# Final phase: order and lag of the layernorm stages, timing of the residual loads, and the small statistics operations on the vector engine

A Trainium2 kernel in raw Bass, reviewed for correctness before it was run.

## The reference

~~~python
import numpy as np
import jax
import jax.numpy as jnp
def _softmax(x, axis=-1):
    return jax.nn.softmax(x, axis=axis)
def _gelu(x):
    return jax.nn.gelu(x, approximate=True)
def _silu(x):
    return jax.nn.silu(x)
def _sigmoid(x):
    return jax.nn.sigmoid(x)
def _layernorm(x, axis=-1, eps=1e-05):
    m = jnp.mean(x, axis=axis, keepdims=True)
    v = jnp.var(x, axis=axis, keepdims=True)
    return (x - m) / jnp.sqrt(v + eps)
def _scatter_add(tgt, idx, src, axis=0):
    return tgt.at[idx].add(src)
def _segment_sum(src, seg, n):
    return jax.ops.segment_sum(src, seg, n)
kernel_name = 'mk_seq_preln_d1_jaxref_r4_46ddff'
def setup_inputs(seed: int=0):
    np.random.seed(seed)
    _w = jnp.asarray
    def _L0_attn_setup():
        import jax, jax.numpy as jnp
        import numpy as np
        B, L, D, H = (1, 512, 256, 16)
        d = D // H
        def _forward(x, Wqkv_w, Wqkv_b, out_w, out_b, W_static, Lambda_raw, Gamma, gate_w1, gate_b1, gate_w2, gate_b2):
            Bb, Ll, Dm = x.shape
            Hh = Gamma.shape[0]
            dd = Dm // Hh
            scale = 1.0 / np.sqrt(dd)
            qkv = (x @ Wqkv_w + Wqkv_b).reshape(Bb, Ll, 3, Hh, dd)
            q = jnp.transpose(qkv[:, :, 0], (0, 2, 1, 3))
            k = jnp.transpose(qkv[:, :, 1], (0, 2, 1, 3))
            v = jnp.transpose(qkv[:, :, 2], (0, 2, 1, 3))
            scores = jnp.einsum('bhid,bhjd->bhij', q, k) * scale
            causal_mask = jnp.triu(jnp.full((Ll, Ll), -10000.0, dtype=scores.dtype), 1)
            attn = jax.nn.softmax(scores + causal_mask, axis=-1)
            y_softmax = jnp.einsum('bhij,bhjd->bhid', attn, v)
            retention = 1.0 - jax.nn.sigmoid(Lambda_raw)
            k_stp = k * scale
            def step(state, inp):
                q_t, k_t, v_t = inp
                hebbian = v_t[..., :, None] * k_t[..., None, :]
                state = retention * state + Gamma * hebbian
                y_t = jnp.einsum('bhij,bhj->bhi', W_static + state, q_t)
                return (state, y_t)
            state0 = jnp.zeros((Bb, Hh, dd, dd), x.dtype)
            qT = jnp.moveaxis(q, 2, 0)
            kT = jnp.moveaxis(k_stp, 2, 0)
            vT = jnp.moveaxis(v, 2, 0)
            _, ys = jax.lax.scan(step, state0, (qT, kT, vT))
            y_stp = jnp.moveaxis(ys, 0, 2)
            g = jax.nn.gelu(x @ gate_w1 + gate_b1, approximate=False)
            alpha = jax.nn.sigmoid(g @ gate_w2 + gate_b2)
            alpha = jnp.transpose(alpha, (0, 2, 1))[..., None]
            y = alpha * y_softmax + (1.0 - alpha) * y_stp
            y = jnp.transpose(y, (0, 2, 1, 3)).reshape(Bb, Ll, Dm)
            return y @ out_w + out_b
        key = jax.random.key(seed)
        ks = jax.random.split(key, 8)
        s = 1.0 / np.sqrt(D)
        return {'x': jax.random.normal(ks[0], (B, L, D), jnp.float32), 'Wqkv_w': jax.random.normal(ks[1], (D, 3 * D), jnp.float32) * s, 'Wqkv_b': jnp.zeros((3 * D,), jnp.float32), 'out_w': jax.random.normal(ks[2], (D, D), jnp.float32) * s, 'out_b': jnp.zeros((D,), jnp.float32), 'W_static': jnp.zeros((H, d, d), jnp.float32), 'Lambda_raw': jax.random.uniform(ks[3], (H, d, d), jnp.float32, -3.0, 3.0), 'Gamma': jax.random.uniform(ks[4], (H, d, d), jnp.float32, -0.5 / np.sqrt(d), 0.5 / np.sqrt(d)), 'gate_w1': jax.random.normal(ks[5], (D, D // 2), jnp.float32) * s, 'gate_b1': jnp.zeros((D // 2,), jnp.float32), 'gate_w2': jax.random.normal(ks[6], (D // 2, H), jnp.float32) * (1.0 / np.sqrt(D // 2)), 'gate_b2': jnp.zeros((H,), jnp.float32)}
    _L0_attn_in = _L0_attn_setup()
    def _L0_ffn_setup():
        import jax, jax.numpy as jnp
        import numpy as np
        FP8_MAX = 448.0
        def quant_fp8(x):
            amax = jnp.max(jnp.abs(x)).astype(jnp.float32)
            scale = jnp.minimum(FP8_MAX / jnp.maximum(amax, 1e-12), FP8_MAX)
            x_fp8 = jnp.clip(x * scale, -FP8_MAX, FP8_MAX).astype(jnp.float8_e4m3fn)
            return (x_fp8, 1.0 / scale)
        key = jax.random.key(seed)
        k1, k2, k3 = jax.random.split(key, 3)
        B, S, IN, OUT = (4, 2048, 256, 256)
        input = jax.random.normal(k1, (B, S, IN), dtype=jnp.float32)
        bound = 1.0 / np.sqrt(IN)
        weight = jax.random.uniform(k2, (OUT, IN), dtype=jnp.float32, minval=-bound, maxval=bound)
        bias = jax.random.uniform(k3, (OUT,), dtype=jnp.float32, minval=-bound, maxval=bound)
        return {'input': input, 'weight': weight, 'bias': bias}
    _L0_ffn_in = _L0_ffn_setup()
    _d = {'L0_attn_x': _L0_attn_in['x'], 'L0_attn_Wqkv_w': _L0_attn_in['Wqkv_w'], 'L0_attn_Wqkv_b': _L0_attn_in['Wqkv_b'], 'L0_attn_out_w': _L0_attn_in['out_w'], 'L0_attn_out_b': _L0_attn_in['out_b'], 'L0_attn_W_static': _L0_attn_in['W_static'], 'L0_attn_Lambda_raw': _L0_attn_in['Lambda_raw'], 'L0_attn_Gamma': _L0_attn_in['Gamma'], 'L0_attn_gate_w1': _L0_attn_in['gate_w1'], 'L0_attn_gate_b1': _L0_attn_in['gate_b1'], 'L0_attn_gate_w2': _L0_attn_in['gate_w2'], 'L0_attn_gate_b2': _L0_attn_in['gate_b2'], 'L0_ffn_weight': _L0_ffn_in['weight'], 'L0_ffn_bias': _L0_ffn_in['bias']}
    _x0 = _d['L0_attn_x']
    _d['L0_attn_x'] = jax.random.normal(jax.random.fold_in(jax.random.key(seed), 1), (1, 4096, 256), dtype=_x0.dtype)
    del _x0
    return _d
def reference(L0_attn_x, L0_attn_Wqkv_w, L0_attn_Wqkv_b, L0_attn_out_w, L0_attn_out_b, L0_attn_W_static, L0_attn_Lambda_raw, L0_attn_Gamma, L0_attn_gate_w1, L0_attn_gate_b1, L0_attn_gate_w2, L0_attn_gate_b2, L0_ffn_weight, L0_ffn_bias):
    def _L0_attn_ref(x, Wqkv_w, Wqkv_b, out_w, out_b, W_static, Lambda_raw, Gamma, gate_w1, gate_b1, gate_w2, gate_b2):
        import jax, jax.numpy as jnp
        import numpy as np
        B, L, D, H = (1, 512, 256, 16)
        d = D // H
        def _forward(x, Wqkv_w, Wqkv_b, out_w, out_b, W_static, Lambda_raw, Gamma, gate_w1, gate_b1, gate_w2, gate_b2):
            Bb, Ll, Dm = x.shape
            Hh = Gamma.shape[0]
            dd = Dm // Hh
            scale = 1.0 / np.sqrt(dd)
            qkv = (x @ Wqkv_w + Wqkv_b).reshape(Bb, Ll, 3, Hh, dd)
            q = jnp.transpose(qkv[:, :, 0], (0, 2, 1, 3))
            k = jnp.transpose(qkv[:, :, 1], (0, 2, 1, 3))
            v = jnp.transpose(qkv[:, :, 2], (0, 2, 1, 3))
            scores = jnp.einsum('bhid,bhjd->bhij', q, k) * scale
            causal_mask = jnp.triu(jnp.full((Ll, Ll), -10000.0, dtype=scores.dtype), 1)
            attn = jax.nn.softmax(scores + causal_mask, axis=-1)
            y_softmax = jnp.einsum('bhij,bhjd->bhid', attn, v)
            retention = 1.0 - jax.nn.sigmoid(Lambda_raw)
            k_stp = k * scale
            def step(state, inp):
                q_t, k_t, v_t = inp
                hebbian = v_t[..., :, None] * k_t[..., None, :]
                state = retention * state + Gamma * hebbian
                y_t = jnp.einsum('bhij,bhj->bhi', W_static + state, q_t)
                return (state, y_t)
            state0 = jnp.zeros((Bb, Hh, dd, dd), x.dtype)
            qT = jnp.moveaxis(q, 2, 0)
            kT = jnp.moveaxis(k_stp, 2, 0)
            vT = jnp.moveaxis(v, 2, 0)
            _, ys = jax.lax.scan(step, state0, (qT, kT, vT))
            y_stp = jnp.moveaxis(ys, 0, 2)
            g = jax.nn.gelu(x @ gate_w1 + gate_b1, approximate=False)
            alpha = jax.nn.sigmoid(g @ gate_w2 + gate_b2)
            alpha = jnp.transpose(alpha, (0, 2, 1))[..., None]
            y = alpha * y_softmax + (1.0 - alpha) * y_stp
            y = jnp.transpose(y, (0, 2, 1, 3)).reshape(Bb, Ll, Dm)
            return y @ out_w + out_b
        return _forward(x, Wqkv_w, Wqkv_b, out_w, out_b, W_static, Lambda_raw, Gamma, gate_w1, gate_b1, gate_w2, gate_b2)
    def _L0_ffn_ref(input, weight, bias):
        import jax, jax.numpy as jnp
        import numpy as np
        FP8_MAX = 448.0
        def quant_fp8(x):
            amax = jnp.max(jnp.abs(x)).astype(jnp.float32)
            scale = jnp.minimum(FP8_MAX / jnp.maximum(amax, 1e-12), FP8_MAX)
            x_fp8 = jnp.clip(x * scale, -FP8_MAX, FP8_MAX).astype(jnp.float8_e4m3fn)
            return (x_fp8, 1.0 / scale)
        prev_shape = input.shape
        x2d = input.reshape(-1, weight.shape[1])
        w_fp8, w_scale = quant_fp8(weight)
        x_fp8, x_scale = quant_fp8(x2d)
        acc = jnp.matmul(x_fp8.astype(jnp.float32), w_fp8.astype(jnp.float32).T)
        out2d = (acc * (x_scale * w_scale) + bias).astype(jnp.bfloat16)
        out = out2d.reshape(*prev_shape[:-1], weight.shape[0]).astype(input.dtype)
        return out
    x = L0_attn_x
    x = x + _L0_attn_ref(_layernorm(x, axis=-1), L0_attn_Wqkv_w, L0_attn_Wqkv_b, L0_attn_out_w, L0_attn_out_b, L0_attn_W_static, L0_attn_Lambda_raw, L0_attn_Gamma, L0_attn_gate_w1, L0_attn_gate_b1, L0_attn_gate_w2, L0_attn_gate_b2)
    x = x + _L0_ffn_ref(_layernorm(x, axis=-1), L0_ffn_weight, L0_ffn_bias)
    return x
_drawn_inputs = setup_inputs
def setup_inputs(seed=0):
    import zlib
    import numpy as np
    out = dict(_drawn_inputs(seed))
    spreads = {'L0_attn_Wqkv_b': (0.0, 0.1),
     'L0_attn_out_b': (0.0, 0.1),
     'L0_attn_W_static': (0.0, 0.1),
     'L0_attn_gate_b1': (0.0, 0.653),
     'L0_attn_gate_b2': (0.0, 0.567)}
    factors = {}
    for name, (base, spread) in spreads.items():
        noise = np.random.default_rng([zlib.crc32(name.encode()), seed]).standard_normal(out[name].shape)
        drawn = base * np.exp(spread * noise) if base else spread * noise
        out[name] = jnp.asarray(drawn.astype(out[name].dtype))
    for name, factor in factors.items():
        out[name] = (out[name] * factor).astype(out[name].dtype)
    return out
~~~

## The kernel before

This version passed the check below.

Parts that the change does not touch are left out, as marked.

~~~python
import struct
from contextlib import ExitStack
import concourse.bass as bass
from concourse import mybir
F32 = mybir.dt.float32
BF16 = mybir.dt.bfloat16
F16 = mybir.dt.float16
I32 = mybir.dt.int32
ALU = mybir.AluOpType
ACT = mybir.ActivationFunctionType
AX = mybir.AxisListType
P = 128
T, D, H = 4096, 256, 16
HD = D // H
CH = 512
NCH = T // CH
TPC = CH // P
NT = T // P
GH = 4
NG = H // GH
HALF = 2
HPH = H // HALF
GATE = D // 2
VW = 32
VN = HD + 1
SPLIT_Q = (0, 0, 1)
SPLIT_K = (0, 1, 0)
KS = len(SPLIT_Q) * HD
KR = KS + 2
SIDES = 2
SIDE = P // SIDES
PAIRS = GH // SIDES
GAIN = 64.0
SHIFT_UNIT = 2.0 ** 15
SHIFT_UNITS = struct.unpack("f", 2 * struct.pack("e", SHIFT_UNIT))[0]
X_GAIN = 2.0 ** 10
W_GAIN = 2.0 ** 13
SPLIT_PRODUCTS = ((0, 0), (0, 1), (1, 0))
SCALE = HD ** -0.5
SCORE_SCALE = SCALE / GAIN ** 2
MASKED = -10000.0 / SCORE_SCALE
EPS = 1e-5
# ... lines 43 to 45 left out
EXPONENT_BITS = 0x7F800000
ORDER = (3, 4, 5, 6, 7, 2, 1, 0)
FIRST = 5
FIRST_USERS = 3
LONG_END = 1 + max(s for s in range(NCH) if ORDER[s] >= FIRST)
KEY_TILES = tuple(TPC * (c + 1) for c in ORDER)
TILE_AT = tuple(sum(KEY_TILES[:s]) for s in range(NCH))
TILES = sum(KEY_TILES)
MAXES = tuple(GH * TPC * (c + 1) for c in ORDER)
MAX_AT = tuple(sum(MAXES[:s]) for s in range(NCH))
N_MAX = sum(MAXES)
ITEMS = [(s, n) for s in range(NCH) for n in range(MAXES[s])]
AHEAD = MAXES[0] + MAXES[1]
SHIFT_LEAD = 1
OUT_LEAD = 2
BLOCKS = CH // 4
PAIR = CH // 2
PLACES = 2
Q_PAD = CH + PLACES
UNITS = 64
SWEEP = 16
N_SWEEPS = UNITS // SWEEP
BATCH = 4
N_BATCHES = UNITS // BATCH
SWEEP_BATCHES = SWEEP // BATCH
BURST = 2 * BATCH
N_BURSTS = UNITS // BURST
SWEEP_BURSTS = SWEEP // BURST
STATES = 4
PERIOD = TILES // N_BATCHES
LAST_PERIOD = 8
SLOT_AT, V_AFTER, KQ_AFTER, LAG_AFTER = 4, 1, 1, 2
P_SLOTS = 3
V_LAG = 2
GATES_AT, PREFETCH_AT, PREFETCHED = 126, 130, 2
WHOLE = 2
S_BANKS = 3
M_BANKS = 4
O_BANK = S_BANKS + M_BANKS
O_SPARE, SPARE_FROM = S_BANKS, 5
PLAIN_TILE = "USSMMvSSMMw"
BURST_TILE = "USSMMRMMSSMMV"
SCAN_TILE = "USSRvSSMMw"
LAG_TILE = "USSMMVSSMMR"
ALL_BANKS = S_BANKS + M_BANKS
RING = 2 * BATCH
UNITS_PER_CHUNK = 7
STORES_PER_CHUNK = 16 * (3 + 2 + 1)
LOADS_PER_CHUNK = 16 * 2
N_SCALE = 6
N_WEIGHTS = 11
PAD = 1024
STACK_LOADS = SIDES * len(SPLIT_K)
SHIFTED = 16 * 2 * SIDES
FIRST_USE = {0: "first", 2: "long", 3: "rest"}
LOADS = {
# ... lines 102 to 114 left out
PAIRS_FIRST = MAXES[0] // SIDES
PAIRS_AT = {5: (3, 4, 5, 5), 6: (0, 0, 1, 2, 3, 4, 5), 7: (0, 0, 1, 2, 2, 3, 4, 4, 5)}
PROJ_BANK, FIRST_MAX_BANK, TAIL_MAX_BANK, ROWS_BANK = 2, 4, 0, 6
EARLY_PAIRS = {6: 1}
MAX_BANKS = (FIRST_MAX_BANK, TAIL_MAX_BANK)
EARLY = [name for name in LOADS if LOADS[name][2] < 0]
LATER = [name for name in LOADS if LOADS[name][2] >= 0]
# ... lines 122 to 130 left out
def recurrence_steps(last):
    period = LAST_PERIOD if last else PERIOD
    moves, slots = {}, {}
    def add(at, t, *step):
        at.setdefault(max(t, 0), []).append(step)
    for B in range(N_BATCHES):
        t = period * B + SLOT_AT
        if B % 2 == 1:
            add(slots, t, "burst", 0, B // 2)
        for k in range(BATCH):
            if not (last and B + 2 >= N_BATCHES):
                at, when = (slots, t) if B % 2 == 1 else (moves, t + 1 + k)
                add(at, when, "scale", 0, BATCH * (B + 2) + k)
            if not (last and B + 3 >= N_BATCHES):
                add(moves, t + V_AFTER + k, "v_load", 0, BATCH * (B + 3) + k)
        if not (last and B + 1 >= N_BATCHES):
            add(slots, t, "scan", 0, B + 1)
    if last:
        add(moves, GATES_AT, "gate_sums", 0, 0)
        add(moves, GATES_AT + 1, "gate_exp", 0, 0)
        add(moves, GATES_AT + 2, "gate_inverse", 0, 0)
        for n in range(PREFETCHED):
            add(moves, PREFETCH_AT, "prefetch", 0, n)
    for b in range(1, N_SWEEPS + (0 if last else 1)):
        add(moves, period * (SWEEP_BATCHES * b - 5) + SLOT_AT + KQ_AFTER, "kq_load", 0, b)
        add(slots, period * (SWEEP_BATCHES * b - 3) + SLOT_AT + LAG_AFTER, "lag", 0, b)
    return moves, slots
def first_steps():
    loads = [("load", 0, name, n) for name in EARLY for n in range(transfers(name))]
    steps = [("load_units", 0, 0)] + [x for x in loads if x[2] not in (f"q{ORDER[0]}", f"q{ORDER[1]}", "k_first")]
    release = None
    for s, n in ITEMS[:AHEAD]:
        if s > 0:
# ... lines 164 to 288 left out
FIRST_STEPS = first_steps()
# ... lines 290 to 293 left out
FIRST_TURNS, TURNS = turn_numbers(FIRST_STEPS), [turn_numbers(steps) for steps in STEPS]
TURNS_AT = [len(FIRST_TURNS) + sum(len(TURNS[n]) for n in range(group)) for group in range(NG)]
TURN_CREDIT = 2 * NCH
FIRST_LAGS = 1
STEP_LAGS = N_SWEEPS
FIRST_EMPTIED = emptied_before(FIRST_STEPS, {})[0]
# ... lines 300 to 303 left out
def preln_attention_ffn_kernel(nc, x, wqkv, bqkv, out_w, out_b, w_static, lam, gamma, gate_w1,
                               gate_b1, gate_w2, gate_b2, ffn_wt, ffn_b, out):
    ctx = ExitStack()
    with ctx:
        def sb(name, shape, dt=F32, where=ctx):
            return where.enter_context(nc.sbuf_tensor(name, shape, dt))
        def sem(name):
            return ctx.enter_context(nc.semaphore(name))
        PS = ctx.enter_context(nc.psum_tensor("PS", [P, 8, CH], F32))
        qk_parts = nc.dram_tensor("qk_parts", [2, 2 * D, T], F16).ap()
        qkv_t = nc.dram_tensor("qkv_t", [3 * D, T], F32).ap()
        v_rows = nc.dram_tensor("v_rows", [NG, P, NT, GH * VN], F32).ap()
        y_soft = nc.dram_tensor("y_soft", [T, D], F32).ap()
        y_stp_t = nc.dram_tensor("y_stp_t", [HALF, P, PAD + T], F32).ap()
# ... lines 318 to 344 left out
        stats_done, mv_done, rstd_done = sem("stats_done"), sem("mv_done"), sem("rstd_done")
        var_done, var2 = sem("var_done"), sem("var2")
        xn_ready = free_sem("xn_ready", 2)
        xnt_ready = free_sem("xnt_ready", 4)
# ... lines 349 to 378 left out
        carried, weighed = free_sem("carried", HALF * HD // BATCH), free_sem("weighed", 2 * BATCH)
        lag_products, lag_ready = sem("lag_products"), free_sem("lag_ready", 1)
        lag_emptied = free_sem("lag_emptied", STEP_LAGS)
        lag_weighted = free_sem("lag_weighted", 1)
        middle_scaled, middle_made = sem("middle_scaled"), free_sem("middle_made", 1)
        weights_peak = sem("weights_peak")
        gains_ready, weights_made = sem("gains_ready"), sem("weights_made")
        burst_done = free_sem("burst_done", 2)
        stp_stored = [free_sem(f"stp_stored{k}", 16) for k in range(2)]
        soft_loaded = [sem(f"soft_loaded{k}") for k in range(2)]
        x_again = [sem(f"x_again{k}") for k in range(2)]
        stp_turned, diff_made, diff_weighted = free_sem("stp_turned", 2), free_sem("diff_made", 2), sem("diff_weighted")
        xb_made, y_made, y_turned = free_sem("xb_made", 2), free_sem("y_made", 2), sem("y_turned")
        yt_evac, attn_ready, x1_made = free_sem("yt_evac", 2), free_sem("attn_ready", 2), free_sem("x1_made", 2)
        mean2, squares_made, rstd2, nmr2 = sem("mean2"), sem("squares_made"), sem("rstd2"), sem("nmr2")
        xn2_made, amax_made, amax_all = sem("xn2_made"), sem("amax_made"), sem("amax_all")
        scale_chain, peak_ready = sem("scale_chain"), sem("peak_ready")
        scaled_ahead, trial_made = sem("scaled_ahead"), sem("trial_made")
        scaled, exponent_done, magic_done = sem("scaled"), sem("exponent_done"), sem("magic_done")
        shifted, rounded, r_turned = sem("shifted"), free_sem("rounded", 2), free_sem("r_turned", 2)
        rt_evac, ffn_ready = free_sem("rt_evac", 2), free_sem("ffn_ready", 2)
        ffn_biased, ffn_turned, out_made = free_sem("ffn_biased", 2), free_sem("ffn_turned", 2), free_sem("out_made", 2)
        out_stored = [free_sem(f"out_stored{k}", 16) for k in range(2)]
        early = ctx.enter_context(ExitStack())
        Q_st = sb("Q_st", [P, NCH, PAIRS, CH], F16, where=early)
        K_first = sb("K_first", [P, PAIRS, FIRST * CH], F16, where=early)
        decay_x = sb("decay_x", [P, HALF * SWEEP_BATCHES, BATCH * (BLOCKS + 1)], where=early)
        sum_e = sb("sum_e", [P, HALF, HD, PLACES, VW], where=early)
        lag_sum = sb("lag_sum", [P, HALF, P], where=early)
        pmax = sb("pmax", [P, 2, GH * TPC, NCH], where=early)
        neg_max = sb("neg_max", [P, 2, GH * TPC], where=early)
# ... lines 410 to 416 left out
        def load_mixed(sp, n):
            sp.dma_start(soft[:, n % 2], soft_rows[:, ORDER[n]:ORDER[n] + 1]).then_inc(soft_loaded[n % 2], 16)
            sp.dma_start(stp[:, n % 2], y_stp_t[:, :, PAD + ORDER[n] * CH:PAD + (ORDER[n] + 1) * CH]
                         .rearrange("f p t -> p f t")).then_inc(soft_loaded[n % 2], 16)
        def load_residual(sp, n):
            sp.dma_start(xres[:, n % 2], x_rows[:, ORDER[n]:ORDER[n] + 1]).then_inc(x_again[n % 2], 16)
        pro = ExitStack()
        with pro:
# ... lines 425 to 448 left out
            rstd = sb("rstd", [P, TPC], where=pro)
            var_eps = sb("var_eps", [P, TPC], where=pro)
            xn_t = sb("xn_t", [P, 2, 2, HALF, CH], F16, where=pro)
            w_parts = sb("w_parts", [P, 2, HALF, 3 * D], F16, where=pro)
# ... lines 453 to 463 left out
            with nc.Block() as block:
# ... lines 465 to 536 left out
                def _(pool):
                    def power(c1):
                        pool.wait_ge(var_done, c1)
                        pool.tensor_tensor(rstd[:, :], var_eps[:, :], neg_half[:, :], ALU.pow).then_inc(rstd_done, 1)
                    def low_half(c):
                        pool.wait_ge(high_done, c + 1)
# ... lines 543 to 695 left out
                def _(act):
# ... lines 697 to 699 left out
                    for dst, src in [
# ... lines 701 to 709 left out
                        act.dma_start(dst, src).then_inc(weights_loaded, 16)
                    def columns(it, par):
                        for c in range(HALF):
                            act.wait_ge(xnt_ready, it * 4 + par * 2 + c + 5)
# ... lines 714 to 771 left out
                def _(dve):
                    def moments(it, par):
# ... lines 774 to 784 left out
                        dve.wait_ge(mv_done, c1)
                        dve.tensor_scalar(var_eps[:, :], mv[:, :, 1], EPS, None, ALU.add).then_inc(var_done, 1)
                    def normalise(it, par):
                        dve.wait_ge(rstd_done, it * 2 + par + 1)
                        dve.wait_ge(xnt_ready, it * 4 + par * 2 + 2)
# ... lines 790 to 819 left out
                    dve.wait_ge(peak_found, 3)
                    dve.tensor_scalar(w_unit[:, 0:1], w_unit[:, 2:3], 1e-30, None, ALU.max).then_inc(unit_ready, 1)
                    dve.wait_ge(unit_ready, 1)
                    dve.tensor_scalar(w_unit[:, 1:2].bitcast(I32), w_unit[:, 0:1].bitcast(I32), EXPONENT_BITS, None,
# ... lines 824 to 826 left out
                    dve.wait_ge(peak_found, 4)
                    dve.tensor_scalar(w_unit[:, 2:3], w_unit[:, 0:1], W_GAIN, None, ALU.mult).then_inc(unit_ready, 1)
                    dve.tensor_scalar(w_unit[:, 3:4], w_unit[:, 1:2], 1.0 / (W_GAIN * X_GAIN), None, ALU.mult)\
                        .then_inc(unit_ready, 1)
# ... lines 831 to 836 left out
                    dve.wait_ge(scales_ready, 3)
                    dve.tensor_scalar(bounds[:, :], bounds[:, :], 1e-30, None, ALU.max).then_inc(scales_ready, 1)
                    dve.wait_ge(scales_ready, 4)
                    dve.reciprocal(ratio[:, :], bounds[:, 0:HALF]).then_inc(scales_ready, 1)
# ... lines 841 to 847 left out
                    dve.wait_ge(bounds_ready, 4)
                    dve.tensor_scalar(chan_scale[:, 0:HALF], ratio[:, :], GAIN, None, ALU.mult).then_inc(bounds_ready, 1)
                    dve.reciprocal(chan_scale[:, HALF:4], ratio[:, :]).then_inc(bounds_ready, 1)
                    dve.wait_ge(bounds_ready, 6)
# ... lines 852 to 855 left out
                    dve.wait_ge(unit_ready, 4)
                    dve.tensor_scalar(chan_gain[:, :], chan_scale[:, :], w_unit[:, 3:4], None, ALU.mult).then_inc(scales_ready, 1)
                    low_weights(w_parts[:, 1, :, 2 * D:3 * D], wqkv_sb[:, :, 2 * D:3 * D], w_parts[:, 0, :, 2 * D:3 * D], 2)
                    low_weights(w1_parts[:, 1], w1_sb[:, :, :], w1_parts[:, 0], 3)
# ... lines 860 to 949 left out
        with att:
# ... lines 951 to 969 left out
            with nc.Block() as block:
# ... lines 971 to 1076 left out
                def _(pool):
                    def columns(B):
                        first = (B // SWEEP_BATCHES % HALF) * HD + B % SWEEP_BATCHES * BATCH
                        return slice(first, first + BATCH)
# ... lines 1081 to 1098 left out
                    def block_sums(g, B):
                        n1 = g * N_BATCHES + B + 1
                        own = sums[:, B % 2]
                        for k in range(0, BATCH, 2):
                            slot = BATCH * (B % 2) + k
                            pool.wait_ge(u_scaled, g * UNITS + BATCH * B + k + 2)
                            pool.tensor_tensor(pairs[:, B % 2, k:k + 2], pairs[:, B % 2, k:k + 2],
                                               v_exp[:, slot:slot + 2, 1:CH:2], ALU.add).then_inc(pair_made, 1)
                        pool.wait_ge(carried, n1)
                        pool.sem_inc(beats, 1)
                        pool.tensor_copy(own[:, :, 0], carry[:, columns(B)]).then_inc(sums_made, 1)
                        pool.wait_ge(pair_made, n1 * 2)
                        pool.sem_inc(beats, 1)
                        pool.tensor_tensor(own[:, :, 1:], pairs[:, B % 2, :, 0:PAIR:2],
                                           decay[:, 1, columns(B)].unsqueeze(2).broadcast_to([P, BATCH, BLOCKS]), ALU.mult)\
                            .then_inc(quad_scaled, 1)
                        pool.wait_ge(quad_scaled, n1)
                        pool.tensor_tensor(own[:, :, 1:], own[:, :, 1:], pairs[:, B % 2, :, 1:PAIR:2], ALU.add)\
                            .then_inc(sums_made, 1)
                    def weigh(g, B):
                        n1 = g * N_BATCHES + B + 1
                        own = odd[:, B % 2]
                        whole, middle = own[:, :, 0:2 * BLOCKS:2], own[:, :, 1:2 * BLOCKS:2]
                        pool.wait_ge(scanned, n1)
                        pool.sem_inc(beats, 1)
                        pool.tensor_copy(carry[:, columns(B)], own[:, :, 2 * BLOCKS]).then_inc(carried, 1)
                        pool.tensor_tensor(middle, whole,
                                           decay[:, 1, columns(B)].unsqueeze(2).broadcast_to([P, BATCH, BLOCKS]), ALU.mult)\
                            .then_inc(middle_scaled, 1)
                        pool.wait_ge(middle_scaled, n1)
                        pool.tensor_tensor(middle, middle, pairs[:, B % 2, :, 0:PAIR:2], ALU.add).then_inc(middle_made, 1)
                        pool.wait_ge(burst_done, g * N_BURSTS + B // 2 + 1)
                        pool.wait_ge(middle_made, n1 + 1)
                        q = q_rows[:, B // SWEEP_BATCHES % 2].rearrange("p (c e) -> p c e", e=PLACES)
                        for k in range(BATCH):
                            pool.tensor_tensor(state[:, B % STATES, k].rearrange("p (c e) -> p c e", e=PLACES),
                                               own[:, k, 0:PAIR + 1].unsqueeze(2).broadcast_to([P, PAIR + 1, PLACES]), q,
                                               ALU.mult).then_inc(weighed, 1)
                    def group_batches(g, last):
# ... lines 1138 to 1163 left out
                def _(pe):
# ... lines 1165 to 1187 left out
                    def wait_emptied(group, before, turns_before):
                        if before is None:
                            return
                        kind, n = before
# ... lines 1192 to 1241 left out
                    def burst(g, n, bank):
# ... lines 1243 to 1257 left out
                        for k in range(BATCH):
                            for e, q in groups:
                                own = state[:, (2 * n + q) % STATES, k]
                                mm = pe.matmul(rows(e, q), sum_e[:, half, first + q * BATCH + k, e, :],
                                               own[:, 1 + e:1 + e + PLACES * (PAIR - 1) + 1:PLACES],
                                               start=False, stop=(k == BATCH - 1))
                        mm.then_inc(burst_done, 1)
# ... lines 1265 to 1300 left out
                def _(act):
                    def walk(group, steps):
                        for step in steps:
# ... lines 1304 to 1311 left out
                            elif kind == "scale":
                                col = (s // SWEEP % HALF) * HD + s % SWEEP
                                B = s // BATCH
# ... lines 1315 to 1340 left out
                def _(dve):
                    def walk(group, steps):
                        for step in steps:
# ... lines 1344 to 1358 left out
                            elif kind == "shift_split":
                                dve.wait_ge(shift_turned, g * NCH + s + 1)
                                dve.wait_ge(shift_loaded[s % 2], g * (SHIFTED * NCH // 2) + SHIFTED * (s // 2 + 1))
                                turned = PS[0:GH * TPC, step[3], 0:P]
                                dve.tensor_scalar(shift[:, s % 2, 0, :], turned, 1.0 / SHIFT_UNIT, None, ALU.mult)\
                                    .then_inc(shift_high, 1)
                                dve.wait_ge(shift_high, g * NCH + s + 1)
# ... lines 1366 to 1378 left out
                            elif kind == "gate_sums":
                                dve.tensor_tensor(z[:, :, :], z[:, :, :], b2_sb[:, :].unsqueeze(1).broadcast_to([P, NT, H]), ALU.add)\
                                    .then_inc(gate_chain, 1)
                            elif kind == "gate_inverse":
                                dve.wait_ge(gate_exp, 1)
                                dve.tensor_scalar(alpha[:, :, :], alpha[:, :, :], 1.0, None, ALU.add).then_inc(gate_chain, 1)
                                dve.wait_ge(gate_chain, 2)
                                dve.reciprocal(alpha[:, :, :], alpha[:, :, :]).then_inc(gate_chain, 1)
                            elif kind == "scan":
# ... lines 1388 to 1390 left out
                                dve.tensor_tensor_scan(odd[:, s % 2].rearrange("p u (x e) -> p (u x) e", e=2)[:, :, 0],
                                                       decay_x[:, s % (HALF * SWEEP_BATCHES), :],
                                                       sums[:, s % 2].rearrange("p u x -> p (u x)"), 0.0, ALU.mult, ALU.add)\
                                    .then_inc(scanned, 1)
                    dve.sem_inc(begun, 1)
                    dve.memset(PS[:, O_BANK, :], 0.0).then_inc(ones_ready, 1)
                    walk(0, FIRST_STEPS)
                    for group in range(NG):
                        walk(group, STEPS[group])
        fin = ExitStack()
        with fin:
            x1 = sb("x1", [P, NT, D], where=fin)
            xn2 = sb("xn2", [P, NT, D], where=fin)
            xb = sb("xb", [P, 2, TPC, D], where=fin)
            diff = sb("diff", [P, 2, TPC, D], where=fin)
            y = sb("y", [P, 2, TPC, D], where=fin)
            y_t = sb("y_t", [P, 2, HALF, CH], where=fin)
            sums_x = sb("sums_x", [P, 2 * TPC], where=fin)
            squares = sb("squares", [P, 2 * TPC], where=fin)
            rstd = sb("rstd2", [P, 2 * TPC], where=fin)
            var_eps = sb("var_eps2", [P, 2 * TPC], where=fin)
            neg_mean = sb("neg_mean", [P, 2 * TPC], where=fin)
            nmr = sb("nmr2", [P, 2 * TPC], where=fin)
            amax = sb("amax", [P, NCH], where=fin)
            small = sb("small", [P, 8], where=fin)
            trial = sb("trial", [P, TPC], where=fin)
            peaks = sb("peaks", [P, P], where=fin)
            scl = sb("scl", [P, 2, TPC * D], where=fin)
            magic = sb("magic", [P, 2, TPC * D], where=fin)
            moved = sb("moved", [P, 2, TPC * D], where=fin)
            r_bf = sb("r_bf", [P, 2, TPC, D], BF16, where=fin)
            r_t = sb("r_t", [P, 2, HALF, CH], BF16, where=fin)
            ffn_t = sb("ffn_t", [P, 2, HALF, CH], BF16, where=fin)
            o_f = sb("o_f", [P, 2, TPC, D], where=fin)
            out_rows = out.rearrange("(n b p e) d -> p n b (e d)", p=P, b=2, e=PLACES)
            def tiles(it, par):
                return bass.ds(it * (2 * TPC) + par * TPC, TPC)
            def unrolled(*stages):
                for k in range(NCH + max(lag for lag, _ in stages)):
                    for lag, stage in stages:
# ... lines 1431 to 1438 left out
                            stage(it + (par - lag) // 2, (par - lag) % 2)
                for k in range(peeled):
                    step(k // 2, k % 2, False)
                with engine.Fori(peeled // 2, NCH // 2) as it:
                    step(it, 0, True)
                    step(it, 1, True)
                for k in range(NCH, NCH + depth):
                    step(k // 2, k % 2, False)
            with nc.Block() as block:
                @block.sync
                def _(sp):
                    for n in range(PREFETCHED, NCH):
                        sp.wait_ge(diff_made, n + 1)
                        sp.wait_ge(stp_turned, n + 1)
                        load_mixed(sp, n)
                        sp.wait_ge(xb_made, n + 1)
                        load_residual(sp, n)
                    for n in range(NCH):
                        sp.wait_ge(out_made, n + 3)
                        sp.dma_start(out_rows[:, ORDER[n]:ORDER[n] + 1], o_f[:, n % 2]).then_inc(out_stored[n % 2], 16)
                    for par in range(2):
                        sp.wait_ge(out_stored[par], 16 * (NCH // 2 + 1))
                @block.gpsimd
                def _(pool):
                    def weigh(it, par):
                        pool.wait_ge(gate_chain, 3)
                        pool.wait_ge(diff_made, it * 2 + par + 3)
                        pool.tensor_tensor(diff[:, par].rearrange("p j (h v) -> p j h v", h=H),
                                           diff[:, par].rearrange("p j (h v) -> p j h v", h=H),
                                           alpha[:, ORDER[it * 2 + par] * TPC:(ORDER[it * 2 + par] + 1) * TPC, :].unsqueeze(3).broadcast_to([P, TPC, H, HD]),
                                           ALU.mult).then_inc(diff_weighted, 1)
                    def power(it, par):
                        pool.wait_ge(var2, it * 2 + par + 1)
                        own = slice(par * TPC, (par + 1) * TPC)
                        pool.tensor_tensor(rstd[:, own], var_eps[:, own], neg_half[:, :], ALU.pow).then_inc(rstd2, 1)
                        pool.wait_ge(rstd2, it * 2 + par + 1)
                        pool.tensor_tensor(nmr[:, own], neg_mean[:, own], rstd[:, own], ALU.mult).then_inc(nmr2, 1)
                    def residual(it, par):
                        pool.wait_ge(x_again[par], it * 16 + 16)
                        pool.wait_ge(x1_made, it * 2 + par + 1)
                        pool.tensor_tensor(xb[:, par], xres[:, par],
                                           outb_sb[:, :].unsqueeze(1).broadcast_to([P, TPC, D]), ALU.add)\
                            .then_inc(xb_made, 1)
                    unrolled((0, weigh), (1, residual), (3, power))
                    pool.tensor_scalar(trial[:, :], neg_half[:, :], neg_half[:, 0:1], FP8_MAX, ALU.mult, ALU.min)\
                        .then_inc(trial_made, 1)
# ... lines 1485 to 1550 left out
                def _(act):
                    def columns(it, par):
                        act.wait_ge(y_turned, it * 2 + par + 1)
                        act.wait_ge(attn_ready, it * 2 + par + 1)
                        for c in range(HALF):
                            act.activation(y_t[:, par, c, :], PS[:, 4 + c, :], ACT.Identity).then_inc(yt_evac, 1)
                    def deviate(it, par):
                        act.wait_ge(mean2, it * 2 + par + 1)
                        for j in range(TPC):
                            n = par * TPC + j
                            row = bass.ds(it * (2 * TPC) + par * TPC + j, 1)
                            ins = act.activation(xn2[:, row, :], x1[:, row, :], ACT.Square,
                                                 bias=neg_mean[:, n:n + 1], accum_out=squares[:, n:n + 1])
                        ins.then_inc(squares_made, 1)
                    def normalise(it, par):
                        act.wait_ge(nmr2, it * 2 + par + 1)
                        for j in range(TPC):
                            row = bass.ds(it * (2 * TPC) + par * TPC + j, 1)
                            ins = act.activation(xn2[:, row, :], x1[:, row, :], ACT.Identity,
                                                 bias=nmr[:, par * TPC + j:par * TPC + j + 1],
                                                 scale=rstd[:, par * TPC + j:par * TPC + j + 1])
                        ins.then_inc(xn2_made, 1)
                    unrolled((1, columns), (3, normalise), (2, deviate))
                    def rounded_columns(it, par):
                        act.wait_ge(r_turned, it * 2 + par + 3)
                        act.wait_ge(ffn_ready, it * 2 + par + 1)
                        act.activation(r_t[:, par].rearrange("p c t -> p (c t)"), PS[:, par, :].bitcast(BF16),
                                       ACT.Identity).then_inc(rt_evac, 1)
                    def dequantise(it, par):
                        act.wait_ge(ffn_ready, it * 2 + par + 3)
                        act.wait_ge(ffn_turned, it * 2 + par + 1)
                        for f in range(HALF):
                            ins = act.activation(ffn_t[:, par, f, :], PS[:, 2 + 2 * par + f, :], ACT.Identity,
                                                 bias=ffnb_sb[:, f:f + 1], scale=small[:, 6:7])
                        ins.then_inc(ffn_biased, 1)
                    act.wait_ge(scale_chain, N_SCALE)
                    pipeline(act, (0, rounded_columns), (0, dequantise))
                @block.vector
                def _(dve):
                    def by_head(rows):
                        return rows.rearrange("p j (h i) -> p j h i", h=HPH)
                    def recurrence(par, half):
                        return PS[:, 2 * par + half, :].rearrange("p (j i h) -> p j h i", j=TPC, i=HD)
                    def difference(it, par):
                        dve.wait_ge(stp_turned, it * 2 + par + 3)
                        for f in range(HALF):
                            cols = slice(f * P, (f + 1) * P)
                            ins = dve.tensor_tensor(by_head(diff[:, par, :, cols]), recurrence(par, f),
                                                    by_head(soft[:, par, :, cols]), ALU.subtract)
                        ins.then_inc(diff_made, 1)
                    def merge(it, par):
                        dve.wait_ge(diff_weighted, it * 2 + par + 1)
                        for f in range(HALF):
                            cols = slice(f * P, (f + 1) * P)
                            ins = dve.tensor_tensor(by_head(y[:, par, :, cols]), recurrence(par, f),
                                                    by_head(diff[:, par, :, cols]), ALU.subtract)
                        ins.then_inc(y_made, 1)
                    def add_attention(it, par):
                        dve.wait_ge(attn_ready, it * 2 + par + 3)
                        dve.wait_ge(xb_made, it * 2 + par + 3)
                        for j in range(TPC):
                            row = bass.ds(it * (2 * TPC) + par * TPC + j, 1)
                            ins = dve.scalar_tensor_tensor(out=x1[:, row, :].rearrange("p a n -> p (a n)"),
                                                           in0=PS[:, 6 + j // 2, (j % 2) * D:(j % 2 + 1) * D], scalar=1.0,
                                                           in1=xb[:, par, j, :], op0=ALU.mult, op1=ALU.add,
                                                           accum_out=sums_x[:, par * TPC + j:par * TPC + j + 1])
                        ins.then_inc(x1_made, 1)
                        dve.wait_ge(x1_made, it * 2 + par + 3)
                        own = slice(par * TPC, (par + 1) * TPC)
                        dve.tensor_scalar(neg_mean[:, own], sums_x[:, own], -1.0 / D, None, ALU.mult).then_inc(mean2, 1)
                    def variance(it, par):
                        dve.wait_ge(squares_made, it * 2 + par + 1)
                        own = slice(par * TPC, (par + 1) * TPC)
                        dve.tensor_scalar(var_eps[:, own], squares[:, own], 1.0 / D, EPS, ALU.mult, ALU.add).then_inc(var2, 1)
                    def largest(it, par):
                        dve.wait_ge(xn2_made, it * 2 + par + 1)
                        dve.tensor_reduce(amax[:, bass.ds(it * 2 + par, 1)],
                                          xn2[:, tiles(it, par), :].rearrange("p j n -> p (j n)"), AX.X, ALU.max,
                                          apply_absolute_value=True).then_inc(amax_made, 1)
                    unrolled((0, difference), (1, merge), (4, largest), (3, variance), (2, add_attention))
                    dve.wait_ge(amax_made, NCH)
                    dve.tensor_reduce(small[:, 0:1], amax[:, :], AX.X, ALU.max).then_inc(peak_ready, 1)
                    dve.wait_ge(peak_ready, 1)
                    dve.tensor_copy(peaks[:, :], small[:, 0:1].broadcast_to([P, P])).then_inc(peak_ready, 1)
                    n_scale = 0
                    def link(ins):
                        nonlocal n_scale
                        n_scale += 1
                        ins.then_inc(scale_chain, 1)
                        dve.wait_ge(scale_chain, n_scale)
                    dve.wait_ge(amax_all, 1)
                    link(dve.tensor_reduce(small[:, 1:2], PS[:, 4, 0:P], AX.X, ALU.max))
                    link(dve.tensor_scalar(small[:, 2:3], small[:, 1:2], 1e-12, None, ALU.max))
                    link(dve.reciprocal(small[:, 3:4], small[:, 2:3]))
                    link(dve.tensor_scalar(small[:, 4:5], small[:, 3:4], FP8_MAX, FP8_MAX, ALU.mult, ALU.min))
                    link(dve.reciprocal(small[:, 5:6], small[:, 4:5]))
                    link(dve.tensor_tensor(small[:, 6:7], small[:, 5:6], w_step[:, :], ALU.mult))
                    def quantise(it, par):
# ... lines 1649 to 1653 left out
                        else:
                            dve.wait_ge(scaled_ahead, n1 - 2)
                            dve.sem_inc(beats, 1)
                        dve.tensor_scalar(magic[:, par].bitcast(I32), scl[:, par].bitcast(I32), EXPONENT_BITS, None,
                                          ALU.bitwise_and).then_inc(exponent_done, 1)
                        dve.wait_ge(exponent_done, n1)
# ... lines 1660 to 1662 left out
                        dve.scalar_tensor_tensor(out=moved[:, par], in0=scl[:, par], scalar=-FP8_MAX, in1=magic[:, par],
                                                 op0=ALU.max, op1=ALU.add).then_inc(shifted, 1)
                        dve.wait_ge(shifted, n1)
                        dve.wait_ge(r_turned, n1)
                        dve.tensor_tensor(r_bf[:, par].rearrange("p j n -> p (j n)"), moved[:, par], magic[:, par],
                                          ALU.subtract).then_inc(rounded, 1)
                    def add_ffn(it, par):
                        dve.wait_ge(ffn_turned, it * 2 + par + 3)
                        dve.wait_ge(out_stored[par], it * 16 + 16)
                        dve.tensor_tensor(o_f[:, par], x1[:, tiles(it, par), :],
                                          PS[:, 6 + par, :].bitcast(BF16).rearrange("p (j n) -> p j n", n=D), ALU.add)\
                            .then_inc(out_made, 1)
                    pipeline(dve, (0, quantise), (2, add_ffn))
def kernel(L0_attn_x, L0_attn_Wqkv_w, L0_attn_Wqkv_b, L0_attn_out_w, L0_attn_out_b, L0_attn_W_static,
# ... lines 1677 to 1701 left out
    args = {n: nc.dram_tensor(n, a.shape, F32, kind="ExternalInput").ap() for n, a in inputs.items()}
    out = nc.dram_tensor("out", [T, D], F32, kind="ExternalOutput").ap()
# ... lines 1704 to 1707 left out
~~~

## The change

The change reorders the software pipeline of the last phase, which mixes the two attention outputs, projects, adds the residual and normalises. The sync queue issues the next mixed load ahead of the previous chunk's residual load. The scalar engine squares a newer chunk before it normalises an older one, and the vector engine takes the absolute maximum one step later, so that neither engine waits on a result still in progress. The two tiny statistics operations become `scalar_tensor_tensor` against constant rows of ones and of epsilon, with the same arithmetic as before.

~~~diff
--- before.py
+++ after.py
@@ -390,8 +390,9 @@
         stp_turned, diff_made, diff_weighted = free_sem("stp_turned", 2), free_sem("diff_made", 2), sem("diff_weighted")
         xb_made, y_made, y_turned = free_sem("xb_made", 2), free_sem("y_made", 2), sem("y_turned")
         yt_evac, attn_ready, x1_made = free_sem("yt_evac", 2), free_sem("attn_ready", 2), free_sem("x1_made", 2)
         mean2, squares_made, rstd2, nmr2 = sem("mean2"), sem("squares_made"), sem("rstd2"), sem("nmr2")
+        rows_set = sem("rows_set")
         xn2_made, amax_made, amax_all = sem("xn2_made"), sem("amax_made"), sem("amax_all")
         scale_chain, peak_ready = sem("scale_chain"), sem("peak_ready")
         scaled_ahead, trial_made = sem("scaled_ahead"), sem("trial_made")
         scaled, exponent_done, magic_done = sem("scaled"), sem("exponent_done"), sem("magic_done")
@@ -1406,8 +1407,10 @@
             y = sb("y", [P, 2, TPC, D], where=fin)
             y_t = sb("y_t", [P, 2, HALF, CH], where=fin)
             sums_x = sb("sums_x", [P, 2 * TPC], where=fin)
             squares = sb("squares", [P, 2 * TPC], where=fin)
+            ones_row = sb("ones_row", [P, TPC], where=fin)
+            eps_row = sb("eps_row", [P, TPC], where=fin)
             rstd = sb("rstd2", [P, 2 * TPC], where=fin)
             var_eps = sb("var_eps2", [P, 2 * TPC], where=fin)
             neg_mean = sb("neg_mean", [P, 2 * TPC], where=fin)
             nmr = sb("nmr2", [P, 2 * TPC], where=fin)
@@ -1450,10 +1453,13 @@
                     for n in range(PREFETCHED, NCH):
                         sp.wait_ge(diff_made, n + 1)
                         sp.wait_ge(stp_turned, n + 1)
                         load_mixed(sp, n)
-                        sp.wait_ge(xb_made, n + 1)
-                        load_residual(sp, n)
+                        if n > PREFETCHED:
+                            sp.wait_ge(xb_made, n)
+                            load_residual(sp, n - 1)
+                    sp.wait_ge(xb_made, NCH)
+                    load_residual(sp, NCH - 1)
                     for n in range(NCH):
                         sp.wait_ge(out_made, n + 3)
                         sp.dma_start(out_rows[:, ORDER[n]:ORDER[n] + 1], o_f[:, n % 2]).then_inc(out_stored[n % 2], 16)
                     for par in range(2):
@@ -1569,9 +1575,9 @@
                             ins = act.activation(xn2[:, row, :], x1[:, row, :], ACT.Identity,
                                                  bias=nmr[:, par * TPC + j:par * TPC + j + 1],
                                                  scale=rstd[:, par * TPC + j:par * TPC + j + 1])
                         ins.then_inc(xn2_made, 1)
-                    unrolled((1, columns), (3, normalise), (2, deviate))
+                    unrolled((1, columns), (2, deviate), (3, normalise))
                     def rounded_columns(it, par):
                         act.wait_ge(r_turned, it * 2 + par + 3)
                         act.wait_ge(ffn_ready, it * 2 + par + 1)
                         act.activation(r_t[:, par].rearrange("p c t -> p (c t)"), PS[:, par, :].bitcast(BF16),
@@ -1586,8 +1592,11 @@
                     act.wait_ge(scale_chain, N_SCALE)
                     pipeline(act, (0, rounded_columns), (0, dequantise))
                 @block.vector
                 def _(dve):
+                    dve.memset(ones_row[:, :], 1.0).then_inc(rows_set, 1)
+                    dve.memset(eps_row[:, :], EPS).then_inc(rows_set, 1)
+                    dve.wait_ge(rows_set, 2)
                     def by_head(rows):
                         return rows.rearrange("p j (h i) -> p j h i", h=HPH)
                     def recurrence(par, half):
                         return PS[:, 2 * par + half, :].rearrange("p (j i h) -> p j h i", j=TPC, i=HD)
@@ -1616,19 +1625,21 @@
                                                            accum_out=sums_x[:, par * TPC + j:par * TPC + j + 1])
                         ins.then_inc(x1_made, 1)
                         dve.wait_ge(x1_made, it * 2 + par + 3)
                         own = slice(par * TPC, (par + 1) * TPC)
-                        dve.tensor_scalar(neg_mean[:, own], sums_x[:, own], -1.0 / D, None, ALU.mult).then_inc(mean2, 1)
+                        dve.scalar_tensor_tensor(out=neg_mean[:, own], in0=sums_x[:, own], scalar=-1.0 / D, in1=ones_row[:, :],
+                                                 op0=ALU.mult, op1=ALU.mult).then_inc(mean2, 1)
                     def variance(it, par):
                         dve.wait_ge(squares_made, it * 2 + par + 1)
                         own = slice(par * TPC, (par + 1) * TPC)
-                        dve.tensor_scalar(var_eps[:, own], squares[:, own], 1.0 / D, EPS, ALU.mult, ALU.add).then_inc(var2, 1)
+                        dve.scalar_tensor_tensor(out=var_eps[:, own], in0=squares[:, own], scalar=1.0 / D, in1=eps_row[:, :],
+                                                 op0=ALU.mult, op1=ALU.add).then_inc(var2, 1)
                     def largest(it, par):
                         dve.wait_ge(xn2_made, it * 2 + par + 1)
                         dve.tensor_reduce(amax[:, bass.ds(it * 2 + par, 1)],
                                           xn2[:, tiles(it, par), :].rearrange("p j n -> p (j n)"), AX.X, ALU.max,
                                           apply_absolute_value=True).then_inc(amax_made, 1)
-                    unrolled((0, difference), (1, merge), (4, largest), (3, variance), (2, add_attention))
+                    unrolled((0, difference), (1, merge), (5, largest), (3, variance), (2, add_attention))
                     dve.wait_ge(amax_made, NCH)
                     dve.tensor_reduce(small[:, 0:1], amax[:, :], AX.X, ALU.max).then_inc(peak_ready, 1)
                     dve.wait_ge(peak_ready, 1)
                     dve.tensor_copy(peaks[:, :], small[:, 0:1].broadcast_to([P, P])).then_inc(peak_ready, 1)
~~~

## The check

The check is the build for the chip, then a run in the instruction-level simulator with its race detector on. The run must end, and the outputs must be finite and agree with the reference within bounds. The ways it can end:

A. it passes
B. a data race: two accesses to the same memory (SBUF, PSUM or DRAM) that nothing orders, a PSUM bank conflict among them
C. a semaphore race: a wait that different increments can meet, or an increment or clear that is not ordered with a wait and can change what the wait sees
D. deadlock or hang: instructions wait on each other for ever, whether the build finds the cycle, the simulator stops, or the run times out
E. NaN or inf turns up in an output or on the way
F. wrong values: finite, but they differ from the reference by more than the check allows
G. a read of memory that was never written or still holds another tile's data, or an access out of bounds
H. the build refuses the kernel: no space, an operand or instruction that the hardware rules do not allow, or a check of the builder such as low-precision accumulation
I. the chip stops the program with an error

## The review, before the run

Number the chunks k = 0..7. In `unrolled`, a stage of lag L handles chunk s-L at step s, in the listed order. `free_sem(..., 2)` is read as starting with two credits.

**Residual loads.** `load_residual(sp, n - 1)` follows `wait_ge(xb_made, n)`, so n-2 residuals are made and chunk n-3 is done. That chunk was the last user of `xres[:, (n-1) % 2]`. The tail waits for `NCH`, so chunks 0..5 are done, and loads chunk 7. Chunks 2..7 are each loaded once. Safe.

**Deadlock.** The mixed load n needs difference(n-2). DVE reaches that after add_attention(n-5), whose residual was loaded earlier. ACT step s waits in deviate(s-2) for DVE add_attention(s-2), in DVE step s. That step needs squares(s-3) from ACT step s-1 and xn2(s-5) from ACT step s-2. No cycle found.

**Constant rows.** Two memsets give two increments, and `wait_ge(rows_set, 2)` precedes any use. The memory is new in `fin`, after the preceding Block. Shapes are [P, 4] on both inputs. `x * (-1/D) * 1` and `x / D + EPS` keep the old values.

**`squares`, `var_eps`, `rstd`, `nmr` (two halves by parity).**
- deviate(k+2) overwrites `squares`. ACT has already run normalise(k), which waited on `nmr2` and so on `var2`. Safe.
- variance(k+2) runs at DVE step k+5, after largest(k), so normalise(k) and power(k) are done. Overwriting `var_eps` is safe.
- power(k+2) waits on that variance, so overwriting `rstd` and `nmr` is also safe.

**`neg_mean` (two halves by parity): least trust.** DVE add_attention(k+2) overwrites the half that ACT deviate(k) and Pool power(k) read for chunk k.

The ACT reader is covered by `squares_made`. The Pool reader is `pool.tensor_tensor(nmr[:, own], neg_mean[:, own], rstd[:, own], ALU.mult)`.

Before the change, two chains covered it:
- At lag 4, largest(k) ran in DVE step k+4 ahead of add_attention(k+2). Its wait on `xn2_made` implied normalise(k), hence `nmr2`(k).
- variance(k+1), in the same step, waited on deviate(k+1). ACT issued that after normalise(k) in step k+3.

Both chains are now gone. With lag 5, DVE step k+4 runs largest(k-1). ACT step k+3 is now columns(k+2), deviate(k+1), normalise(k), so `squares_made`(k+1) no longer implies normalise(k).

The other waits before the overwrite, with k = 0:
- DVE step 4 is difference(4), merge(3), variance(1), add_attention(2).
- merge(3) waits for weigh(3), the first item of Pool step 3.
- add_attention(2) waits `xb_made` >= 5, so residual(2) is made. Pool step 3 is weigh(3), residual(2), power(0), so this increment comes before the read in question.
- `attn_ready` for chunk 2 needs columns(2), the first item of ACT step 3, ahead of normalise(0).
- variance(1) needs only deviate(1).
- difference(4) needs the stp turn and load of chunk 4. The sync queue's waits reach differences and residuals, never `nmr2`.

Consumers of power(0) are normalise(0) and later ACT work, and Pool work from weigh(4) on. These reach DVE from merge(4) in DVE step 5 on, after the overwrite. Nothing visible orders the Pool read of `neg_mean[:, 0:4]` before the DVE write. The pattern repeats for k = 0..5.

In time the read probably wins: the Pool operations are four columns wide, while DVE first runs four 256-column additions. The values would then be right, so this shows as an ordering fault rather than wrong numbers. A detector that follows semaphore order should report it.

**Remaining doubts.** The PE stages are not shown, but a wait on `nmr2` there would be odd. One more semaphore could exceed the limit, since the total is not visible.

Chances: A 0.17, B 0.73, C 0.02, D 0.03, E 0.01, F 0.01, G 0.01, H 0.02, I 0.00.

Forecast: B.

## The result

The version failed with a data race.

~~~text
RaceCondition: Single-core race (core 0)
WRITE(neg_mean) without proper synchronization with prior op READ(neg_mean) which is Pool instruction #1130, but this WRITE is only synchronized with Pool instructions through #1128.
Prior Instruction I-30476 :  PL TensorTensor wait:S[rstd2]>=1 out=[dt.float32@nmr2_set:[[8, 128], [1, 4]]] in=[dt.float32@neg_mean_set:[[8, 128], [1, 4]], dt.float32@rstd2_set:[[8, 128], [1, 4]]] op=AluOpType.mult  update:S[nmr2]++1
Current Instruction I-31043 : DVE TensorScalarPtr wait:S[x1_made]>=5 out=[dt.float32@neg_mean_set:[[8, 128], [1, 4]]] in=[dt.float32@sums_x_set:[[8, 128], [1, 4]], -0.00390625, dt.float32@ones_row_set:[[4, 128], [1, 4]]] op0=AluOpType.mult reverse0=False op1=AluOpType.mult reverse1=False apply_transpose=False is_tensor_scalar_addr=False is_scalar_tensor_tensor=True is_tensor_tensor_scan=False negate_second_output=False  update:S[mean2]++1
~~~

## The repair

A later version passed the same check. Against the failing version:

~~~diff
--- before.py
+++ after.py
@@ -1619,18 +1619,20 @@
                         dve.wait_ge(xb_made, it * 2 + par + 3)
                         for j in range(TPC):
                             row = bass.ds(it * (2 * TPC) + par * TPC + j, 1)
                             ins = dve.scalar_tensor_tensor(out=x1[:, row, :].rearrange("p a n -> p (a n)"),
                                                            in0=PS[:, 6 + j // 2, (j % 2) * D:(j % 2 + 1) * D], scalar=1.0,
                                                            in1=xb[:, par, j, :], op0=ALU.mult, op1=ALU.add,
                                                            accum_out=sums_x[:, par * TPC + j:par * TPC + j + 1])
                         ins.then_inc(x1_made, 1)
                         dve.wait_ge(x1_made, it * 2 + par + 3)
+                        if it:
+                            dve.wait_ge(nmr2, it * 2 + par - 1)
                         own = slice(par * TPC, (par + 1) * TPC)
                         dve.scalar_tensor_tensor(out=neg_mean[:, own], in0=sums_x[:, own], scalar=-1.0 / D, in1=ones_row[:, :],
                                                  op0=ALU.mult, op1=ALU.mult).then_inc(mean2, 1)
                     def variance(it, par):
                         dve.wait_ge(squares_made, it * 2 + par + 1)
                         own = slice(par * TPC, (par + 1) * TPC)
                         dve.scalar_tensor_tensor(out=var_eps[:, own], in0=squares[:, own], scalar=1.0 / D, in1=eps_row[:, :],
                                                  op0=ALU.mult, op1=ALU.add).then_inc(var2, 1)
                     def largest(it, par):
~~~

## Why

**The fault.** `neg_mean` has two halves, chosen by `own = slice(par * TPC, (par + 1) * TPC)`. Chunk k+2 therefore overwrites the half that chunk k used. Pool's `power` reads it last: `pool.tensor_tensor(nmr[:, own], neg_mean[:, own], rstd[:, own], ALU.mult).then_inc(nmr2, 1)`. DVE's `add_attention` writes it.

**Which trips.** The read waits `S[rstd2]>=1`. The code has `it * 2 + par + 1`, so it is chunk 0. The write waits `S[x1_made]>=5`. The code has `it * 2 + par + 3`, so it is chunk 2.

**What ordered them before.** Two chains did, and both passed through `normalise` on ACT, which waits on `nmr2`.
- With `(4, largest)`, DVE step 4 ran `largest(0)` before `add_attention(2)`. Its wait on `xn2_made` implied `normalise(0)`, and so the Pool read.
- With ACT listing `(3, normalise), (2, deviate)`, `deviate(1)` came after `normalise(0)`. The wait of `variance(1)` on `squares_made`, ahead of `add_attention(2)`, implied the same.

The change cut both. `(5, largest)` puts chunk 0's maximum in DVE step 5, after the write. `(2, deviate), (3, normalise)` puts `deviate(1)` ahead of `normalise(0)`, so `squares_made` for chunk 1 no longer implies `normalise(0)`.

**The message.** Pool step 3 is `weigh(3)`, `residual(2)`, `power(0)`. DVE's wait on `xb_made` for chunk 2 covers `residual(2)`. The two instructions after it are the `pow` and the `mult` of `power(0)`. If the tool counts one number per Pool instruction, the add of `residual(2)` is #1128, the `pow` #1129 and the `mult` #1130. That fits "only synchronized with Pool instructions through #1128".

**The repair.** It adds
`if it:`
`dve.wait_ge(nmr2, it * 2 + par - 1)`
before the write. `nmr2` is a plain `sem` counting from zero, and the reading instruction itself increments it. For chunk k the wait is k-1, which means `power(k-2)` has finished. Chunk 2 waits for 1 and chunk 7 for 6. Chunks 0 and 1 overwrite nothing, so `if it` skips them.

This is a cure: the write is held until the read completes. It closes no cycle, because `power(k-2)` needs only `variance(k-2)`, from the DVE step before, and Pool work that precedes it. The later version passed the same check.

**Not involved.** The new load order in the sync queue, `rows_set`, the constant rows and the switch to `scalar_tensor_tensor` are all kept by the repair. The write stood in the same place before the change.

**Not settled.** Keeping either the old ACT order or `(4, largest)` should, by the code, restore one chain and so order this pair. Neither is shown (not run). The tool names only chunks 0 and 2. The same pattern for chunks 1 to 5 follows from the code. No output values of the failing version are shown.

## On a chip

It could do harm: the Trainium skill's architecture overview says engines run in parallel and synchronise only through semaphores, and none ordered this pair. If DVE overtook Pool, chunk k's `nmr` would take chunk k+2's mean and its normalised rows would be shifted. Pool has only two four-column operations left while DVE still runs four 256-column additions, so by the code the read would probably win; nothing shown measures that.

## The review in hindsight

The review forecast B and named the buffer, both engines and the pair of chunks that the tool later printed. The deciding step was listing every reader of `neg_mean`, including the Pool one, and then asking which waits implied that read before the change. It found two chains, showed that the new lag of `largest` and the new ACT order each removed one, and went through the remaining DVE waits in step 4.

Its remark that `residual(2)` comes "before the read in question" agrees with the tool's synchronisation ending just short of the read. The PE stages are not printed. The review marked them as unseen and judged a wait on `nmr2` there unlikely, and the run shows that no such wait ordered the write. No real flaw shows.

## What to carry to other kernels

When stages of a software pipeline are reordered or given another lag, list every reader of each double-buffered tile on every engine, and find the wait that orders each one before the overwrite. Such an order may exist only through another stage's wait, as here through `xn2_made` and `squares_made`, and vanish though no line of the reader or the writer moved. A wait on the semaphore that the reader itself increments does not lean on another stage's place in the list. Check that its count names the right trip, that every other reader is covered too, and that the wait closes no cycle.
